# A change to a kernel

A Trainium2 kernel in raw Bass. Each change is traced through the code before it is run; then its result is given, and at the end why.

## The inputs

From the reference program:

~~~python
kernel_name = 'mk_recurrent_d1_jaxref_r8_2f2a8e'
~~~

The reference program's inputs, by name, type and shape:

~~~text
L0_attn_hidden_states: float32 [4, 256, 512]
L0_attn_W_in: float32 [2048, 512]
L0_attn_conv_w: float32 [1024, 4]
L0_attn_conv_b: float32 [1024]
L0_attn_Wx: float32 [64, 1024]
L0_attn_dt_ln_w: float32 [32]
L0_attn_b_ln_w: float32 [16]
L0_attn_c_ln_w: float32 [16]
L0_attn_Wdt: float32 [1024, 32]
L0_attn_dt_bias: float32 [1024]
L0_attn_A: float32 [1024, 16]
L0_attn_D_param: float32 [1024]
L0_attn_W_out: float32 [512, 1024]
L0_ffn_gate_w: float32 [8, 512]
L0_ffn_gate_b: float32 [8]
L0_ffn_expert_w: float32 [8, 512, 512]
L0_ffn_expert_b: float32 [8, 512]
~~~

## The kernel

This version passes the check below. Parts that the changes do not touch are left out, as marked.

~~~python
import concourse.bass as bass
from concourse import mybir
from contextlib import ExitStack
F32 = mybir.dt.float32
U32 = mybir.dt.uint32
ALU = mybir.AluOpType
ACT = mybir.ActivationFunctionType
AX = mybir.AxisListType
P = 128
BATCHES, STEPS, HID = 4, 256, 512
CHAN, STATES, TAPS, RANK = 1024, 16, 4, 32
SSM = RANK + 2 * STATES
EXPERTS = 8
TOKENS = BATCHES * STEPS
TT = TOKENS // P
TB = STEPS // P
KT = HID // P
JT = CHAN // P
UNITS = BATCHES * JT
NC = 4
CH = STATES // NC
CW = NC * STEPS
CHUNKS = UNITS * CH
GJ = 4
GW = TB * CHAN // GJ
ETILES = TT + EXPERTS - 1
SLOTS = ETILES * P
LN_EPS, RMS_EPS = 1e-5, 1e-6
PAIRS = UNITS // 2
BP = JT // 2
R_STATE, R_U, R_DELTA, R_YD = 6, 12, 4, 16
POOLED = 1
PRODUCT_AHEAD = 3
B_LOAD_AT = (27, 27, 29, 30)
C_ID, C_TRI, C_ONE = 0, P, 2 * P
C_GRP = 3 * P
C_IOTA = C_GRP + SSM
C_IOTA8 = C_IOTA + EXPERTS
C_STEP = C_IOTA8 + EXPERTS
C_TILE = C_STEP + EXPERTS
C_MASK = C_TILE + ETILES
C_ALL = C_MASK + EXPERTS * TT
V_TAP, V_CB, V_DTB, V_D, V_A = 0, TAPS, TAPS + 1, TAPS + 2, TAPS + 3
V_ALL = V_A + STATES
SUM = 2
U_AT = ((), (2, 4, 9, 20), (0, 3, 6, 19), (3, 15, 17, 18))
G_AT = ((3, 4), (6, 8, 11, 19), (1, 4, 10, 18), (4, 6, 13, 17))
X_AT = (0, 23, 22, 22)
SILU_AT = (6, 23, 21, 21)
E_AT = (13, 15, 18, 21, 25, 27, 30, 31, 34, 39, 42, 45, 48, 52, 56)
O_AT = ((60, 65, 74, 75), (84, 87, 90, 101), (107, 113, 119, 121))
GATHER_AT, SILU_ROWS_AT = (58, 79, 100), (62, 85, 105)
LAST_O_AT = (116, 125)
AFTER = dict(TA=1, UA=2, UC=2, GA=1, XA=1, EV=1, BA=1, OM=2,
             XS=1, XM=1, XR=2, XP=2, XN=3)
BEFORE = dict(D=8, DX=7, DE=6, DP=6, DW=5, DM=3)
XT_BEFORE, Y_AFTER, B_AFTER = 2, 1, 2
ROUTE_AT = (3, 3, 4, 4)
SCATTER_AT, SCATTER_EVERY = 5, 1
FIRST = ("XM", "XS", "UA", "FG", "OL", "E", "DP", "T", "XN", "G", "UC", "OM", "XR", "XP", "D", "XT", "X",
         "CH", "B", "LG", "U", "BL", "RT", "RO", "TA", "DE", "DW", "RP", "OF", "GA", "SC", "OA", "O", "DX", "SU",
         "OP", "LN", "XA", "Y", "BA", "BE", "DM", "EV", "OQ")
LAST = CHUNKS + SUM + Y_AFTER + 2
def timetable():
    at = {q: [] for q in range(-1, LAST + 1)}
    def put(q, *task):
        at[q].append(task)
    at[-1] = [("LN", 0), ("LN", 1), ("LF", 0), ("LF", 1), ("T", 0), ("T", 1), ("TA", 0), ("TA", 1),
              ("LN", 2), ("LN", 3), ("LF", 2), ("LF", 3),
              ("U", 0), ("UA", 0), ("UC", 0), ("U", 1), ("UA", 1), ("UC", 1), ("SU", 0),
              ("U", 2), ("UA", 2), ("UC", 2), ("SU", 1), ("U", 3), ("UA", 3), ("UC", 3), ("SU", 2), ("SU", 3),
              ("LN", 4), ("LN", 5), ("LF", 4), ("LF", 5), ("X", 0), ("XS", 0), ("XM", 0), ("XR", 0), ("G", 0, 0),
              ("XP", 0), ("GA", 0, 0), ("XN", 0), ("LN", 6), ("LN", 7), ("LF", 6),
              ("D", 0), ("BB", 0), ("DX", 0), ("DP", 0), ("DW", 0), ("DM", 0)]
    at[0] = [("T", 2), ("TA", 2), ("T", 3), ("LG", 0), ("LG", 1), ("LF", 7), ("TA", 3), ("G", 0, 1), ("T", 4), ("TA", 4), ("GA", 0, 1), ("T", 5), ("TA", 5),
             ("LG", 2), ("T", 6), ("TA", 6), ("T", 7), ("TA", 7), ("LG", 3), ("LG", 4)]
    at[1] = [("LG", 5)]
    at[2] = [("LG", 6), ("LG", 7)]
    for i in range(UNITS):
        put(CH * (i + 1) + SUM - 1 + Y_AFTER, "Y", i)
    for p in range(PAIRS):
        base = 2 * CH * p
        if p:
            for stage, steps in BEFORE.items():
                put(base - steps, stage, p)
        if p < PAIRS - 1:
            put(base + 2 * CH + SUM + B_AFTER, "B", p)
            put(base + 2 * CH + SUM + B_AFTER + AFTER["BA"], "BA", p)
    for b in range(BATCHES):
        base = max(b - 1, 0) * CH * JT
        for n, r in enumerate(U_AT[b]):
            p = BP * b + n
            put(base + r, "U", p)
            put(base + r + AFTER["UA"], "UA", p)
            put(base + r + AFTER["UC"], "UC", p)
        for n, r in enumerate(G_AT[b]):
            g = GJ - len(G_AT[b]) + n
            put(base + r, "G", b, g)
            put(base + r + AFTER["GA"], "GA", b, g)
        if b:
            for n in range(BP):
                put(base + SILU_AT[b], "SU", BP * b + n)
            put(base + X_AT[b], "X", b)
            for stage in ("XS", "XM", "XR", "XP", "XN"):
                put(base + X_AT[b] + AFTER[stage], stage, b)
        put(base + SILU_AT[b], "SG", b)
# ... lines 107 to 127 left out
        put(q, "BL", h)
        put(q + 1, "BE", h)
    put(end - 2, "OQ")
    put(end + 1, "OL")
    put(end + 2, "OF")
    for tt in range(TB):
        put(LAST_O_AT[tt], "OP", tt)
    for q in range(1, LAST + 1):
        at[q].sort(key=lambda t: FIRST.index("SU" if t[0] in ("SG", "SF") else t[0]))
    return at
TIMES = timetable()
PLAN = [(q, TIMES[q]) for q in range(-1, LAST + 1)]
ORDER = [t for _, ts in PLAN for t in ts]
PE_KINDS = ("T", "U", "X", "XM", "D", "G", "RT", "XT", "E", "B", "O", "OP")
JOBS = [t for t in ORDER if t[0] in PE_KINDS]
SPARE_BANKS = {("U", 2): "wp", ("U", 3): "yp"}
WARM = (3, 1)
BANK, BEFORE_IN_BANK, _had = {}, {}, [None, None]
for _t in JOBS:
    if _t in SPARE_BANKS:
        continue
    _b = 1 - BANK[("OP", 0)] if ("OP", 0) in BANK else len(BANK) % 2
    BANK[_t], BEFORE_IN_BANK[_t], _had[_b] = _b, _had[_b], _t
def pooled(q):
    return q >= CH and q % CH == POOLED
def b_loads(b, c):
    return 16 * (b if c == 0 else b + 1)
def on_vector(chunks):
    return chunks - on_gpsimd(chunks)
def on_gpsimd(chunks):
    return sum(map(pooled, range(chunks)))
def ordinal(task):
    return [t for t in ORDER if t[0] == task[0]].index(task)
def ssm_moe_program(nc, x, w_u, w_g, chan, w_x, w_dt, norm_w, gate_b, gate_w, exp_w, exp_b, w_out, consts, out):
    xs = nc.dram_tensor("tokens_by_expert", (SLOTS, HID), F32, kind="Internal").ap()
    ys = nc.dram_tensor("expert_rows", (SLOTS, HID), F32, kind="Internal").ap()
    bc = nc.dram_tensor("bc_by_state", (BATCHES, 2 * STATES * STEPS), F32, kind="Internal").ap()
    ctx = ExitStack()
    with ctx:
        def sb(name, shape, dt=F32):
            return ctx.enter_context(nc.sbuf_tensor(name, shape, dt))
        def pb(name, shape):
            return ctx.enter_context(nc.psum_tensor(name, shape, F32))
        def sem(name):
            return ctx.enter_context(nc.semaphore(name))
# ... lines 173 to 189 left out
        spx = sb("spx", [P, 2 * STEPS])
# ... lines 191 to 210 left out
        NE = EXPERTS * TT
        at, scratch = 0, {}
# ... lines 213 to 220 left out
        dA = [pb(f"dA{s}", [P, CW]) for s in range(2)]
        wp = pb("wp", [P, 2 * STEPS])
        yp = pb("yp", [P, 2 * STEPS])
# ... lines 224 to 238 left out
        s_out = [sem(f"s_out{t}") for t in range(TB)]
        exp_done, wb_done, pb_done, scan_done, cm_done, nsum_done = (sem(n) for n in (
            "exp_done", "wb_done", "pb_done", "scan_done", "cm_done", "nsum_done"))
        filled = {n: sem(f"filled_{n}") for n in PE_KINDS + ("LG", "BL", "OQ", "OL")}
        freed = {n: sem(f"freed_{n}") for n in PE_KINDS[:-1] + ("LG", "BL")}
        cleared, zeroed, const_half = sem("cleared"), sem("zeroed"), sem("const_half")
        var_done, rstd_done, xn_done = sem("var_done"), sem("rstd_done"), sem("xn_done")
        ua_done, tap_done = sem("ua_done"), sem("tap_done")
        silu_u, silu_g, silu_f, ud_done = sem("silu_u"), sem("silu_g"), sem("silu_f"), sem("ud_done")
        sq_done, ms_done = sem("sq_done"), sem("ms_done")
        rms_log, rms_done = sem("rms_log"), sem("rms_done")
        spx_done, spe_done, spl_done = sem("spx_done"), sem("spe_done"), sem("spl_done")
        dt_half, abs_half, relu_half, exp_half, log_half, delta_half, w_half = (sem(n) for n in (
            "dt_half", "abs_half", "relu_half", "exp_half", "log_half", "delta_half", "w_half"))
        b_spread, b_copied = sem("b_spread"), sem("b_copied")
        delta_done, w_done, wp_done = sem("delta_done"), sem("w_done"), sem("wp_done")
        y_taken = sem("y_taken")
        oneh_done, routed = sem("oneh_done"), sem("routed")
        out_done, tail_mul, tail_done, chain = sem("out_done"), sem("tail_mul"), sem("tail_done"), sem("chain")
        block = ctx.enter_context(nc.Block())
        def state(q):
            return st[:, q % R_STATE, :].rearrange("p (n t) -> p n t", n=NC)
        def bank(task):
            if task in SPARE_BANKS:
                return {"wp": wp, "yp": yp}[SPARE_BANKS[task]]
            return mp[BANK[task]]
        def pair(ring, p, size):
            at = 2 * p % size
            return ring[:, at:at + 2, :].rearrange("p u t -> p (u t)")
        last_pair = wp[:, 0:STEPS], dA[0][:, 0:STEPS]
        def rows_of(b, tt):
            return fg[:, tt, :] if b < 2 else gt[:, 0, b - 2, tt * HID:(tt + 1) * HID]
        @block.sync
        def _(sp):
            def x_tile(t):
                return x[t * P:(t + 1) * P, :]
            for t in range(2):
                sp.dma_start(xn[:, t, :], x_tile(t)).then_inc(l_x[t], 16)
            for j in range(JT):
                sp.dma_start(wu[:, j, :, :], w_u[:, j, :, :]).then_inc(l_wu[j], 16)
                if j in (1, 3, 4):
                    t = {1: 2, 3: 3, 4: 4}[j]
                    sp.dma_start(xn[:, t, :], x_tile(t)).then_inc(l_x[t], 16)
            for t in range(5, TT):
                sp.dma_start(xn[:, t, :], x_tile(t)).then_inc(l_x[t], 16)
            sp.dma_start(wg[:, :, :], w_g).then_inc(l_wg, 16)
            def store_bc(b):
                sp.wait_ge(freed["XM"], b + 1)
                sp.dma_start(bc[b].rearrange("(s t) -> s t", t=STEPS), nt[RANK:SSM, :]).then_inc(s_bc, 16)
            def load_bc(b, c, which):
                sp.wait_ge(s_bc, 16 * (b + 1))
                last = CH * JT * b - CH + c
                if which == 0:
# ... lines 292 to 295 left out
                    src = bc[b, c * CW:(c + 1) * CW]
                    sp.dma_start(bb[:, c * CW:(c + 1) * CW], src.partition_broadcast(P)).then_inc(l_b[c], 16)
                else:
                    if b:
                        sp.wait_ge(cm_done, last + 1)
                    src = bc[b, (CH + c) * CW:(CH + c + 1) * CW]
                    sp.dma_start(cb[:, c * CW:(c + 1) * CW], src.partition_broadcast(P)).then_inc(l_c[c], 16)
            def load_expert_tokens(k):
                if k == 0:
                    sp.wait_ge(s_scat, 16 * TT)
                if k >= 2:
                    sp.wait_ge(filled["XT"], k - 1)
                sp.dma_start(xg[:, k % 2, :], xs[k * P:(k + 1) * P, :]).then_inc(l_xg[k % 2], 16)
            def load_expert_weights(k):
                s = k % 2
                if k == 0:
                    sp.wait_ge(s_scat, 16 * TT)
                    sp.wait_ge(freed["T"], TT)
                if k >= 2:
                    sp.wait_ge(filled["E"], k - 1)
                    sp.wait_ge(freed["E"], k - 1)
                e = sp.value_load(ek[0:1, k:k + 1], min_val=0, max_val=EXPERTS - 1)
                sp.dma_start(ew[:, s, :, :], exp_w[bass.ds(e, 1), :, :, :].rearrange("o p k h -> (o p) k h")).then_inc(l_e[s], 16)
                sp.dma_start(ebr[:, s, :], exp_b[bass.ds(e, 1), :].broadcast_to([P, HID])).then_inc(l_e[s], 16)
            def store_expert_tile(k):
                sp.wait_ge(freed["E"], k + 1)
                sp.dma_start(ys[k * P:(k + 1) * P, :], yr[:, :]).then_inc(s_ys, 16)
            def load_residual(b, tt):
                if b:
                    sp.wait_ge(s_out[tt], 16 * b)
                else:
                    sp.wait_ge(s_zero, 16)
                sp.dma_start(xr[:, tt, :], x_tile(TB * b + tt)).then_inc(l_xr[tt], 16)
# ... lines 329 to 331 left out
            for q, tasks in PLAN[1:]:
# ... lines 333 to 338 left out
                for t in tasks:
# ... lines 340 to 351 left out
                    if t[0] == "EV":
# ... lines 353 to 355 left out
                        if t[1] == ETILES - 1:
                            sp.wait_ge(filled["E"], ETILES)
                            sp.dma_start(wo, w_out).then_inc(l_wo, 16)
                    if t[0] == "OA":
# ... lines 360 to 376 left out
        def _(pool):
            pool.memset(half[:, :], -0.5).then_inc(const_half, 1)
            pool.wait_ge(const_half, 1)
            def product(q):
                i, c = divmod(q, CH)
                pool.wait_ge(l_b[c], b_loads(i // JT, c))
                pool.wait_ge(w_done, i // 2 + 1)
                if q >= R_STATE:
                    pool.wait_ge(nsum_done, q - R_STATE + 1)
                nc.gpsimd.tensor_tensor(state(q), wsb[:, (i % 2) * STEPS:(i % 2 + 1) * STEPS].unsqueeze(1).broadcast_to([P, NC, STEPS]),
                                        bb[:, c * CW:(c + 1) * CW].rearrange("p (n t) -> p n t", n=NC),
                                        ALU.mult).then_inc(pb_done, 1)
            for q, tasks in PLAN:
# ... lines 390 to 401 left out
                for t in tasks:
# ... lines 403 to 406 left out
                    if t[0] == "DP":
                        p = t[1]
                        if p == 0:
                            pool.wait_ge(log_half, 1)
                            pool.wait_ge(relu_half, 1)
                            nc.gpsimd.tensor_tensor(dl[:, 0, :], dl[:, 0, :], spx[:, 0:STEPS], ALU.add).then_inc(delta_half, 1)
                            pool.wait_ge(spl_done, 1)
                            pool.wait_ge(freed["D"], 1)
                            nc.gpsimd.tensor_tensor(dl[:, 1, :], dl[:, 1, :], spx[:, STEPS:2 * STEPS], ALU.add).then_inc(delta_done, 1)
                            continue
                        pool.wait_ge(spl_done, p + 1)
                        pool.wait_ge(freed["D"], p + 1)
                        d = pair(dl, p, R_DELTA)
                        nc.gpsimd.tensor_tensor(d, d, spx[:, :], ALU.add).then_inc(delta_done, 1)
                    if t[0] == "DW":
                        p = t[1]
# ... lines 423 to 433 left out
                    if t[0] == "SC":
                        if t[1] == 0:
                            pool.wait_ge(routed, 1)
                            pool.wait_ge(s_zero, 16)
                            pool.wait_ge(xn_done, TT)
                        pool.indirect_dma_start(xs, bass.IndirectOffsetOnAxis(ap=slot[:, t[1]:t[1] + 1], axis=0),
                                                xn[:, t[1], :], None).then_inc(s_scat, 16)
# ... lines 441 to 463 left out
        def _(act):
# ... lines 465 to 473 left out
            def exps(q):
                i, c = divmod(q, CH)
                j = i % JT
                if q < 2:
                    act.wait_ge(cleared, q + 1)
                if q == 0:
                    act.wait_ge(delta_half, 1)
                elif c == 0:
                    act.wait_ge(delta_done, i // 2 + 1)
                if q >= 2:
                    act.wait_ge(scan_done, q - 1)
                for n in range(NC):
                    at = V_A + NC * c + n
                    last = nc.scalar.activation(dA[q % 2][:, n * STEPS + 1:(n + 1) * STEPS], dl[:, i % R_DELTA, 1:STEPS],
                                                ACT.Exp, scale=ch[:, j, at:at + 1])
                last.then_inc(exp_done, 1)
            def skip(i):
                act.wait_ge(silu_u, i // 2 + 1)
                if i >= 2:
                    act.wait_ge(nsum_done, CH * (i - 2) + 1)
                j = i % JT
                nc.scalar.activation(ud[:, i % 2, :], ur[:, i % R_U, :], ACT.Copy,
                                     scale=ch[:, j, V_D:V_D + 1]).then_inc(ud_done, 1)
            def softplus_half(h, m, abs_done, relu_done, exp_done, log_done):
                s = spx[:, h * STEPS:(h + 1) * STEPS]
                nc.scalar.activation(s, m, ACT.Abs, bias=ch[:, h, V_DTB:V_DTB + 1]).then_inc(abs_done, 1)
                nc.scalar.activation(dl[:, h, :], m, ACT.Relu, bias=ch[:, h, V_DTB:V_DTB + 1]).then_inc(relu_done, 1)
                act.wait_ge(abs_done, 1)
                nc.scalar.activation(s, s, ACT.Exp, scale=-1.0).then_inc(exp_done, 1)
                act.wait_ge(exp_done, 1)
                nc.scalar.activation(s, s, ACT.Ln, bias=1.0).then_inc(log_done, 1)
            def softplus_first_half():
                act.wait_ge(dt_half, 1)
                softplus_half(0, bank(("D", 0))[:, 0:STEPS], abs_half, relu_half, exp_half, log_half)
            def softplus_second_half():
                act.wait_ge(filled["D"], 1)
                softplus_half(1, yp[:, 0:STEPS], spx_done, freed["D"], spe_done, spl_done)
            def table(name):
                nc.scalar.preload_act_table_set(name)
            silus = ("SU", "SG", "SF")
            for q, tasks in PLAN:
                if 0 <= q < CHUNKS:
                    if q == 0:
                        exps(0)
                        softplus_second_half()
                    if q + 1 < CHUNKS:
                        exps(q + 1)
                        if q == 0:
                            skip(0)
                        if (q + 1) % CH == 0:
                            skip((q + 1) // CH)
                for at, t in enumerate(tasks):
                    n = ordinal(t)
                    if t == ("DX", 0):
                        softplus_first_half()
                        continue
                    if q >= 0 and t[0] in silus and (not at or tasks[at - 1][0] not in silus):
                        table("silu_and_others")
                    job = {"TA": "T", "UA": "U", "XS": "X", "GA": "G", "XA": "XT", "BA": "B", "DX": "D"}.get(t[0])
                    if job:
                        act.wait_ge(filled[job], n + 1)
                        m = bank((job,) + t[1:])
                    if t[0] == "TA":
                        nc.scalar.activation(xnt[:, :, t[1] * P:(t[1] + 1) * P],
                                             m[:, 0:KT * P].rearrange("p (k c) -> p k c", k=KT), ACT.Copy
                                             ).then_inc(freed["T"], 1)
                    if t[0] == "UA":
                        p = t[1]
                        if p >= R_U // 2:
# ... lines 543 to 546 left out
                            act.wait_ge(ud_done, 2 * before + 2)
                            act.wait_ge(filled["X"], before // BP + 1)
                        for h in range(2):
                            j = (2 * p + h) % JT
# ... lines 551 to 554 left out
                    if t[0] == "XS":
                        b = t[1]
                        if b >= 1:
                            act.wait_ge(freed["XM"], b)
                            act.wait_ge(filled["D"], BP * b)
                            act.wait_ge(s_bc, 16 * b)
                        nc.scalar.activation(sq[:, :], m[0:SSM, 0:STEPS], ACT.Square).then_inc(sq_done, 1)
# ... lines 562 to 574 left out
                    if t[0] == "XA":
                        if n:
                            act.wait_ge(filled["E"], n)
                        nc.scalar.activation(xgt[:, :, :], m[:, 0:KT * P].rearrange("p (k c) -> p k c", k=KT),
                                             ACT.Copy).then_inc(freed["XT"], 1)
                    if t[0] == "BA":
                        p = t[1]
                        if 2 * p >= R_YD:
                            act.wait_ge(filled["O"], 2 * TB * (p // BP - 1))
                        nc.scalar.activation(pair(yd, p, R_YD), m[:, 0:2 * STEPS], ACT.Copy).then_inc(freed["B"], 1)
                    if t[0] == "BE":
                        act.wait_ge(filled["BL"], t[1] + 1)
                        nc.scalar.activation(yd[:, (UNITS - 2 + t[1]) % R_YD, :], last_pair[t[1]], ACT.Copy
                                             ).then_inc(freed["BL"], 1)
# ... lines 589 to 606 left out
                    if t[0] == "DX":
                        p = t[1]
                        if p >= R_DELTA // 2:
                            act.wait_ge(exp_done, 2 * CH * (p - 1))
                            act.wait_ge(w_done, p - 1)
                        if p:
                            act.wait_ge(delta_done, p)
                        for func in (ACT.Abs, ACT.Relu):
                            for h in range(2):
                                j = (2 * p + h) % JT
                                o = spx[:, h * STEPS:(h + 1) * STEPS] if func == ACT.Abs else dl[:, (2 * p + h) % R_DELTA, :]
                                last = nc.scalar.activation(o, m[:, h * STEPS:(h + 1) * STEPS], func,
                                                            bias=ch[:, j, V_DTB:V_DTB + 1])
                            if func == ACT.Abs:
                                last.then_inc(spx_done, 1)
                        last.then_inc(freed["D"], 1)
                    if t[0] == "DM" and t[1]:
                        p = t[1]
                        act.wait_ge(w_done, p + 1)
                        act.wait_ge(wb_done, on_vector(2 * CH * p))
                        nc.scalar.activation(wp[:, :], wsb[:, :], ACT.Copy).then_inc(wp_done, 1)
                    if t[0] == "DE":
                        p = t[1]
                        act.wait_ge(spx_done, p + 1)
                        nc.scalar.activation(spx[:, :], spx[:, :], ACT.Exp, scale=-1.0).then_inc(spe_done, 1)
                        act.wait_ge(spe_done, p + 1)
                        nc.scalar.activation(spx[:, :], spx[:, :], ACT.Ln, bias=1.0).then_inc(spl_done, 1)
        @block.vector
        def _(dve):
            links = [0]
            def link(ins):
                links[0] += 1
                ins.then_inc(chain, 1)
                dve.wait_ge(chain, links[0])
            nc.vector.memset(xr[:, 0, :], 0.0).then_inc(zeroed, 1)
            for s in range(2):
                last = nc.vector.memset(dA[s][:, 0:CW].rearrange("p (n t) -> p n t", n=NC)[:, :, 0:1], 0.0)
            last.then_inc(cleared, 1)
            def product(q):
                i, c = divmod(q, CH)
                if q // (CH * JT) == 0 and c == 0:
                    dve.wait_ge(b_copied, 1)
                else:
                    dve.wait_ge(l_b[c], b_loads(i // JT, c))
                if i == 0:
                    dve.wait_ge(w_half, 1)
                else:
                    dve.wait_ge(wp_done, i // 2 + 1)
                if q >= R_STATE:
                    dve.wait_ge(nsum_done, q - R_STATE + 1)
                nc.vector.tensor_tensor(state(q), wp[:, (i % 2) * STEPS:(i % 2 + 1) * STEPS].unsqueeze(1).broadcast_to([P, NC, STEPS]),
                                        bb[:, c * CW:(c + 1) * CW].rearrange("p (n t) -> p n t", n=NC),
                                        ALU.mult).then_inc(wb_done, 1)
            def scan(q):
                dve.wait_ge(exp_done, q + 1)
                if pooled(q):
                    dve.wait_ge(pb_done, on_gpsimd(q + 1))
                else:
                    dve.wait_ge(wb_done, on_vector(q + 1))
                nc.vector.tensor_tensor_scan(st[:, q % R_STATE, :], dA[q % 2][:, :], st[:, q % R_STATE, :], 0.0,
                                             ALU.mult, ALU.add).then_inc(scan_done, 1)
            def layernorm(t):
                dve.wait_ge(l_x[t], 16)
                link(nc.vector.bn_stats(stats[:, t, :], xn[:, t, :]))
                link(nc.vector.bn_aggr(mv[:, t, :], stats[:, t, :]))
                nc.vector.tensor_scalar(mv[:, t, 1:2], mv[:, t, 1:2], LN_EPS, None, ALU.add).then_inc(var_done, 1)
            def normalise(t):
                dve.wait_ge(rstd_done, t + 1)
                nc.vector.tensor_scalar(xn[:, t, :], xn[:, t, :], mv[:, t, 0:1], rstd[:, t:t + 1],
                                        ALU.subtract, ALU.mult).then_inc(xn_done, 1)
# ... lines 677 to 690 left out
            def choose(m):
                def v(a):
                    return a[:, :].rearrange("p (t e) -> p t e", e=EXPERTS)
                def by_expert(a):
                    return a.unsqueeze(1).broadcast_to([P, TT, EXPERTS])
                def by_tile(a):
                    return a.unsqueeze(2).broadcast_to([P, TT, EXPERTS])
                nc.vector.tensor_tensor(v(lg), m[:, 0:NE].rearrange("p (t e) -> p t e", e=EXPERTS),
                                        by_expert(rw[:, :]), ALU.add).then_inc(freed["LG"], 1)
                dve.wait_ge(freed["LG"], 1)
                link(nc.vector.tensor_reduce(s8[:, 0, :], v(lg), AX.X, ALU.max))
                link(nc.vector.tensor_tensor(v(eq), v(lg), by_tile(s8[:, 0, :]), ALU.is_equal))
# ... lines 703 to 708 left out
            def route(m):
# ... lines 710 to 717 left out
                count = inc[:, :].rearrange(et, e=EXPERTS)[:, :, TT - 1:TT].broadcast_to([P, EXPERTS, TT])
                steps = cst[:, C_STEP:C_STEP + TT].unsqueeze(1).broadcast_to([P, EXPERTS, TT])
                link(nc.vector.tensor_tensor(eq[:, :].rearrange(et, e=EXPERTS), count, steps, ALU.is_gt))
                link(nc.vector.tensor_reduce(s8[:, 2, :], eq[:, :].rearrange(et, e=EXPERTS), AX.X, ALU.add))
# ... lines 722 to 725 left out
            def place():
                te = "p (t e) -> p t e"
                rank = eq[:, :].rearrange(te, e=EXPERTS)
                link(nc.vector.tensor_tensor(rank, cnt[:, 0:NE].rearrange(te, e=EXPERTS),
                                             tot[:, :].rearrange("p (e t) -> p t e", e=EXPERTS), ALU.add))
                link(nc.vector.tensor_tensor(rank, rank, s8[:, 4, :].unsqueeze(1).broadcast_to([P, TT, EXPERTS]), ALU.add))
                link(nc.vector.tensor_tensor(eq[:, :], eq[:, :], oneh[:, :], ALU.mult))
                link(nc.vector.tensor_reduce(s8[:, 5, :], rank, AX.X, ALU.add))
                link(nc.vector.tensor_copy(slot[:, :], s8[:, 5, :]))
                cmp = big[:, :].rearrange("p (k e) -> p k e", e=EXPERTS)
                link(nc.vector.tensor_tensor(cmp, s8[:, 3, :].unsqueeze(1).broadcast_to([P, ETILES, EXPERTS]),
                                             cst[:, C_TILE:C_TILE + ETILES].unsqueeze(2).broadcast_to([P, ETILES, EXPERTS]),
                                             ALU.is_le))
                link(nc.vector.tensor_reduce(lg[:, 0:ETILES], cmp, AX.X, ALU.add))
                nc.vector.tensor_scalar(ek[:, :], lg[:, 0:ETILES], float(EXPERTS - 1), None, ALU.min).then_inc(routed, 1)
            def copy_first_b():
                dve.wait_ge(b_spread, 1)
                nc.vector.tensor_copy(bb[:, 0:CW], dA[1][:, :]).then_inc(b_copied, 1)
                dve.wait_ge(b_copied, 1)
                nc.vector.memset(dA[1][:, :].rearrange("p (n t) -> p n t", n=NC)[:, :, 0:1], 0.0).then_inc(cleared, 1)
            def first_w(unit, delta, done):
                dve.wait_ge(delta, 1)
                dve.wait_ge(silu_u, 1)
                dve.wait_ge(freed["U"], 3)
                nc.vector.tensor_tensor(wp[:, unit * STEPS:(unit + 1) * STEPS], dl[:, unit, :], ur[:, unit, :],
                                        ALU.mult).then_inc(done, 1)
            for q, tasks in PLAN:
                if 0 <= q < CHUNKS:
                    if q == 0:
                        product(0)
                    scan(q)
                    if q == 0:
                        product(1)
                        first_w(1, delta_done, wp_done)
                    if q + 2 < CHUNKS and not pooled(q + 2):
                        product(q + 2)
                for t in tasks:
                    n = ordinal(t)
                    job = {"UC": "U", "XR": "XM", "RO": "RT", "EV": "E", "OM": "O"}.get(t[0])
                    if job:
                        dve.wait_ge(filled[job], n + 1)
                        m = bank((job,) + t[1:])
                    if t[0] == "LN":
                        layernorm(t[1])
                    if t[0] == "LF":
                        normalise(t[1])
                    if t[0] == "BB":
                        copy_first_b()
                    if t[0] == "UC":
                        if n == 0:
                            dve.wait_ge(l_ch, 16)
                        conv(n, m)
                    if t[0] == "XR":
                        nc.vector.tensor_scalar(sq[:, :], m[0:SSM, 0:STEPS], RMS_EPS, None, ALU.add).then_inc(ms_done, 1)
                    if t[0] == "XN":
                        if n == 0:
                            dve.wait_ge(l_lnw, 16)
                            link(nc.vector.tensor_scalar(lnw[:, :], lnw[:, :], -0.5, None, ALU.mult))
                        dve.wait_ge(rms_done, n + 1)
                        dve.wait_ge(freed["X"], n + 1)
                        m = bank(("XM", t[1]))
                        r = m[0:SSM, STEPS:2 * STEPS]
                        link(nc.vector.scalar_tensor_tensor(out=r, in0=m[0:SSM, 0:STEPS], scalar=RMS_EPS, in1=sq,
# ... lines 789 to 791 left out
                        nc.vector.scalar_tensor_tensor(out=nt[:, :], in0=r, scalar=lnw[:, 0:1], in1=nt[:, :],
                                                       op0=ALU.mult, op1=ALU.mult).then_inc(freed["XM"], 1)
                    if t[0] == "CH":
                        dve.wait_ge(l_cst, 16)
                        dve.wait_ge(l_rw, 16)
                        dve.wait_ge(filled["LG"], TT)
                        choose(logits)
                    if t[0] == "RO":
# ... lines 800 to 804 left out
                    if t[0] == "Y":
# ... lines 806 to 809 left out
                        if i >= 2:
                            dve.wait_ge(filled["B"], i // 2)
                        nc.vector.tensor_tensor(ygt[:, i % 2, :, :], ysum, gt[:, b % 2, :, j * P:(j + 1) * P],
                                                ALU.mult).then_inc(y_taken, 1)
# ... lines 814 to 824 left out
                    if t[0] == "OF":
                        dve.wait_ge(filled["OL"], 1)
                        dve.wait_ge(silu_f, 3)
                        for tt in range(TB):
                            f = rows_of(BATCHES - 1, tt)
                            nc.vector.tensor_tensor(f, bank(("OP", tt))[:, 0:HID], f, ALU.mult).then_inc(tail_mul, 1)
                        dve.wait_ge(tail_mul, TB)
                        dve.wait_ge(l_xr[1], 16 * BATCHES)
                        nc.vector.tensor_tensor(xr[:, 1, :], xr[:, 1, :], f, ALU.add).then_inc(tail_done, 1)
        @block.tensor
        def _(pe):
            def mm(o, l, r, start, stop):
                return nc.tensor.matmul(o, l, r, start=start, stop=stop, skip_group_check=True)
            def flip(o, src, start=True, stop=True):
                return nc.tensor.matmul(o, src, ident, is_transpose=True, start=start, stop=stop, skip_group_check=True)
            def sum_states(q):
                i, c = divmod(q, CH)
                if c == 0:
                    pe.wait_ge(ud_done, i + 1)
                    if i:
                        pe.wait_ge(y_taken, i)
                    else:
                        pe.wait_ge(freed["LG"], 1)
                    for tt in range(TB):
                        flip(ysum[:, tt, :], ud[:, i % 2, tt * P:(tt + 1) * P], start=(tt == 0), stop=False)
                pe.wait_ge(cm_done, q + 1)
                for n in range(NC):
                    for tt in range(TB):
                        at = n * STEPS + tt * P
                        last = flip(ysum[:, tt, :], st[:, q % R_STATE, at:at + P], start=False,
                                    stop=(c == CH - 1 and n == NC - 1))
                last.then_inc(nsum_done, 1)
            def warm(count):
                for _ in range(count):
                    mm(yp[:, 0:2 * P], ident, cst[:, 0:2 * P], True, True)
            pe.wait_ge(l_cst, 16)
            warm(WARM[0])
            for q, tasks in PLAN:
                sum_last = (q - SUM) % CH == 0
                if not sum_last and 0 <= q - SUM < CHUNKS:
                    sum_states(q - SUM)
                for t in tasks:
                    if t[0] == "BB":
                        pe.wait_ge(cleared, 1)
                        for n in range(NC):
                            row = cst[0:SSM, C_ID + RANK + n:C_ID + RANK + n + 1].broadcast_to([SSM, P])
                            last = mm(dA[1][:, n * STEPS:(n + 1) * STEPS], row, nt[:, :], True, True)
                        last.then_inc(b_spread, 1)
                        continue
                    if t[0] not in filled:
                        continue
                    n = ordinal(t)
                    if t in BANK:
                        before = BEFORE_IN_BANK[t]
                        if before:
                            pe.wait_ge(freed[before[0]], ordinal(before) + 1)
                        m = bank(t)
                    if t in SPARE_BANKS:
                        m = bank(t)
                    if t[0] == "T":
                        pe.wait_ge(xn_done, n + 1)
# ... lines 886 to 900 left out
                    if t[0] == "X":
# ... lines 902 to 904 left out
                        for j in range(JT):
                            if j % 2 == 0:
                                pe.wait_ge(silu_u, BP * b + j // 2 + 1)
                            last = mm(m[0:SSM, 0:STEPS], wx[:, j, :], ur[:, (JT * b + j) % R_U, :], j == 0, j == JT - 1)
                    if t[0] == "XM":
                        pe.wait_ge(sq_done, n + 1)
                        last = mm(m[0:SSM, 0:STEPS], cst[0:SSM, C_GRP:C_GRP + SSM], sq[:, :], True, True)
                    if t[0] == "D":
                        p = t[1]
                        b = p // BP
                        if n == 0:
                            pe.wait_ge(l_wdt, 16)
                        pe.wait_ge(freed["XM"], b + 1)
                        for h in range(2):
                            j = (2 * p + h) % JT
                            if p == 0 and h:
                                last.then_inc(dt_half, 1)
                                pe.wait_ge(freed["U"], BP)
                                m = yp[:, :]
                            o = m[:, 0:STEPS] if p == 0 else m[:, h * STEPS:(h + 1) * STEPS]
                            last = mm(o, wdt[:, j * P:(j + 1) * P], nt[0:RANK, :], True, True)
                    if t[0] == "G":
                        _, b, g = t
                        if n == 0:
                            pe.wait_ge(l_wg, 16)
                        tt, col = divmod(g * GW, CHAN)
                        at = (TB * b + tt) * P
                        pe.wait_ge(freed["T"], TB * (b + 1))
                        for k in range(KT):
                            last = mm(m[:, 0:GW], xnt[:, k, at:at + P], wg[:, k, col:col + GW], k == 0, k == KT - 1)
                    if t[0] == "LG":
                        tt = t[1]
                        if n == 0:
                            pe.wait_ge(l_gw, 16)
                            pe.wait_ge(freed["D"], 1)
                        pe.wait_ge(freed["T"], tt + 1)
                        for k in range(KT):
                            last = mm(logits[:, tt * EXPERTS:(tt + 1) * EXPERTS], xnt[:, k, tt * P:(tt + 1) * P], gw[:, k, :],
                                      k == 0, k == KT - 1)
                    if t[0] == "RT":
                        pe.wait_ge(oneh_done, 1)
                        mm(m[:, 0:NE], cst[:, C_TRI:C_TRI + P], oneh[:, :], True, True)
                        last = mm(m[:, NE:2 * NE], cst[:, C_ONE:C_ONE + P], oneh[:, :], True, True)
                    if t[0] == "XT":
                        pe.wait_ge(l_xg[n % 2], 16 * (n // 2 + 1))
                        for k in range(KT):
                            last = flip(m[:, k * P:(k + 1) * P], xg[:, n % 2, k * P:(k + 1) * P])
                    if t[0] == "E":
                        pe.wait_ge(freed["XT"], n + 1)
                        pe.wait_ge(l_e[n % 2], 32 * (n // 2 + 1))
                        for k in range(KT):
                            last = mm(m[:, 0:HID], xgt[:, k, :], ew[:, n % 2, k, :], k == 0, k == KT - 1)
                    if t[0] == "B":
                        p = t[1]
                        pe.wait_ge(y_taken, 2 * p + 2)
                        for h in range(2):
                            for tt in range(TB):
                                at = h * STEPS + tt * P
                                last = flip(m[:, at:at + P], ygt[:, h, tt, :])
                    if t[0] == "O":
                        _, b, tt, h = t
# ... lines 966 to 980 left out
                    if t[0] in ("OP", "OQ", "OL"):
# ... lines 982 to 990 left out
                        for tt, tiles in parts:
                            for j in tiles:
                                last = mm(bank(("OP", tt))[:, 0:HID],
                                          yd[:, (JT * (BATCHES - 1) + j) % R_YD, tt * P:(tt + 1) * P],
                                          wo[:, j, :], j == 0, j == JT - 1)
                    last.then_inc(filled[t[0]], 1)
                if sum_last and 0 <= q - SUM < CHUNKS:
                    sum_states(q - SUM)
# ... lines 999 to 1012 left out
def kernel(**inputs):
# ... lines 1014 to 1017 left out
    def tiled(a, tiles):
        return a.reshape(tiles, P, -1).transpose(1, 0, 2)
# ... lines 1020 to 1039 left out
    args = [nc.dram_tensor(k, v.shape, mybir.dt.from_np(v.dtype), kind="ExternalInput").ap() for k, v in arrays.items()]
    out = nc.dram_tensor("out", (TOKENS, HID), F32, kind="ExternalOutput").ap()
# ... lines 1042 to 1045 left out
~~~

## The check

Each version is built for the chip and then run in the instruction-level simulator with its race detector on. The run must end, and the outputs must be finite and agree with the reference within bounds. A version can fail by a data race, a semaphore race, a deadlock, NaN or inf, wrong values, a read of memory that it has not written, or a refusal by the build. The simulator fills memory that was never written with NaN and refuses most reads of bytes that still belong to an earlier tile.

## Change 1, to the kernel above

~~~diff
--- before.py
+++ after.py
@@ -68,14 +68,15 @@
     at[-1] = [("LN", 0), ("LN", 1), ("LF", 0), ("LF", 1), ("T", 0), ("T", 1), ("TA", 0), ("TA", 1),
               ("LN", 2), ("LN", 3), ("LF", 2), ("LF", 3),
               ("U", 0), ("UA", 0), ("UC", 0), ("U", 1), ("UA", 1), ("UC", 1), ("SU", 0),
-              ("U", 2), ("UA", 2), ("UC", 2), ("SU", 1), ("U", 3), ("UA", 3), ("UC", 3), ("SU", 2), ("SU", 3),
-              ("LN", 4), ("LN", 5), ("LF", 4), ("LF", 5), ("X", 0), ("XS", 0), ("XM", 0), ("XR", 0), ("G", 0, 0),
-              ("XP", 0), ("GA", 0, 0), ("XN", 0), ("LN", 6), ("LN", 7), ("LF", 6),
+              ("U", 2), ("UA", 2), ("UC", 2), ("SU", 1), ("U", 3), ("UA", 3), ("UC", 3), ("T", 2), ("T", 3), ("SU", 2),
+              ("TA", 2), ("TA", 3), ("SU", 3),
+              ("LN", 4), ("LN", 5), ("LF", 4), ("LF", 5), ("X", 0), ("XS", 0), ("XM", 0), ("XR", 0),
+              ("T", 4), ("T", 5), ("LG", 0), ("LG", 1),
+              ("XP", 0), ("TA", 4), ("TA", 5), ("XN", 0), ("LN", 6), ("LN", 7), ("LF", 6), ("CL", 0),
               ("D", 0), ("BB", 0), ("DX", 0), ("DP", 0), ("DW", 0), ("DM", 0)]
-    at[0] = [("T", 2), ("TA", 2), ("T", 3), ("LG", 0), ("LG", 1), ("LF", 7), ("TA", 3), ("G", 0, 1), ("T", 4), ("TA", 4), ("GA", 0, 1), ("T", 5), ("TA", 5),
-             ("LG", 2), ("T", 6), ("TA", 6), ("T", 7), ("TA", 7), ("LG", 3), ("LG", 4)]
-    at[1] = [("LG", 5)]
-    at[2] = [("LG", 6), ("LG", 7)]
+    at[0] = [("T", 6), ("TA", 6), ("LG", 2), ("LG", 3), ("LG", 4), ("LG", 5), ("LG", 6), ("T", 7), ("TA", 7), ("G", 0, 0)]
+    at[1] = [("GA", 0, 0), ("LG", 7), ("G", 0, 1)]
+    at[2] = [("GA", 0, 1)]
     for i in range(UNITS):
         put(CH * (i + 1) + SUM - 1 + Y_AFTER, "Y", i)
     for p in range(PAIRS):
@@ -140,7 +141,7 @@
 ORDER = [t for _, ts in PLAN for t in ts]
 PE_KINDS = ("T", "U", "X", "XM", "D", "G", "RT", "XT", "E", "B", "O", "OP")
 JOBS = [t for t in ORDER if t[0] in PE_KINDS]
-SPARE_BANKS = {("U", 2): "wp", ("U", 3): "yp"}
+SPARE_BANKS = {("U", 2): "yp", ("U", 3): "wp", ("T", 2): "dA0 low", ("T", 3): "dA0 high", ("T", 5): "dA1 low"}
 WARM = (3, 1)
 BANK, BEFORE_IN_BANK, _had = {}, {}, [None, None]
 for _t in JOBS:
@@ -260,7 +261,8 @@
             return st[:, q % R_STATE, :].rearrange("p (n t) -> p n t", n=NC)
         def bank(task):
             if task in SPARE_BANKS:
-                return {"wp": wp, "yp": yp}[SPARE_BANKS[task]]
+                return {"wp": wp, "yp": yp, "dA0 low": dA[0][:, 0:2 * STEPS], "dA0 high": dA[0][:, 2 * STEPS:4 * STEPS],
+                        "dA1 low": dA[1][:, 0:2 * STEPS]}[SPARE_BANKS[task]]
             return mp[BANK[task]]
         def pair(ring, p, size):
             at = 2 * p % size
@@ -494,20 +496,24 @@
                 j = i % JT
                 nc.scalar.activation(ud[:, i % 2, :], ur[:, i % R_U, :], ACT.Copy,
                                      scale=ch[:, j, V_D:V_D + 1]).then_inc(ud_done, 1)
-            def softplus_half(h, m, abs_done, relu_done, exp_done, log_done):
+            def softplus_in(h, m, abs_done, relu_done):
                 s = spx[:, h * STEPS:(h + 1) * STEPS]
                 nc.scalar.activation(s, m, ACT.Abs, bias=ch[:, h, V_DTB:V_DTB + 1]).then_inc(abs_done, 1)
                 nc.scalar.activation(dl[:, h, :], m, ACT.Relu, bias=ch[:, h, V_DTB:V_DTB + 1]).then_inc(relu_done, 1)
+            def softplus_out(h, abs_done, exp_done, log_done):
+                s = spx[:, h * STEPS:(h + 1) * STEPS]
                 act.wait_ge(abs_done, 1)
                 nc.scalar.activation(s, s, ACT.Exp, scale=-1.0).then_inc(exp_done, 1)
                 act.wait_ge(exp_done, 1)
                 nc.scalar.activation(s, s, ACT.Ln, bias=1.0).then_inc(log_done, 1)
             def softplus_first_half():
                 act.wait_ge(dt_half, 1)
-                softplus_half(0, bank(("D", 0))[:, 0:STEPS], abs_half, relu_half, exp_half, log_half)
+                softplus_in(0, bank(("D", 0))[:, 0:STEPS], abs_half, relu_half)
+                softplus_out(0, abs_half, exp_half, log_half)
+                act.wait_ge(filled["D"], 1)
+                softplus_in(1, wp[:, 0:STEPS], spx_done, freed["D"])
             def softplus_second_half():
-                act.wait_ge(filled["D"], 1)
-                softplus_half(1, yp[:, 0:STEPS], spx_done, freed["D"], spe_done, spl_done)
+                softplus_out(1, spx_done, spe_done, spl_done)
             def table(name):
                 nc.scalar.preload_act_table_set(name)
             silus = ("SU", "SG", "SF")
@@ -639,9 +645,8 @@
                 ins.then_inc(chain, 1)
                 dve.wait_ge(chain, links[0])
             nc.vector.memset(xr[:, 0, :], 0.0).then_inc(zeroed, 1)
-            for s in range(2):
-                last = nc.vector.memset(dA[s][:, 0:CW].rearrange("p (n t) -> p n t", n=NC)[:, :, 0:1], 0.0)
-            last.then_inc(cleared, 1)
+            def clear(s):
+                nc.vector.memset(dA[s][:, :].rearrange("p (n t) -> p n t", n=NC)[:, :, 0:1], 0.0).then_inc(cleared, 1)
             def product(q):
                 i, c = divmod(q, CH)
                 if q // (CH * JT) == 0 and c == 0:
@@ -742,11 +747,11 @@
                 dve.wait_ge(b_spread, 1)
                 nc.vector.tensor_copy(bb[:, 0:CW], dA[1][:, :]).then_inc(b_copied, 1)
                 dve.wait_ge(b_copied, 1)
-                nc.vector.memset(dA[1][:, :].rearrange("p (n t) -> p n t", n=NC)[:, :, 0:1], 0.0).then_inc(cleared, 1)
+                clear(1)
             def first_w(unit, delta, done):
                 dve.wait_ge(delta, 1)
                 dve.wait_ge(silu_u, 1)
-                dve.wait_ge(freed["U"], 3)
+                dve.wait_ge(freed["D"], 1)
                 nc.vector.tensor_tensor(wp[:, unit * STEPS:(unit + 1) * STEPS], dl[:, unit, :], ur[:, unit, :],
                                         ALU.mult).then_inc(done, 1)
             for q, tasks in PLAN:
@@ -755,6 +760,7 @@
                         product(0)
                     scan(q)
                     if q == 0:
+                        normalise(TT - 1)
                         product(1)
                         first_w(1, delta_done, wp_done)
                     if q + 2 < CHUNKS and not pooled(q + 2):
@@ -769,6 +775,9 @@
                         layernorm(t[1])
                     if t[0] == "LF":
                         normalise(t[1])
+                    if t[0] == "CL":
+                        dve.wait_ge(freed["T"], 4)
+                        clear(0)
                     if t[0] == "BB":
                         copy_first_b()
                     if t[0] == "UC":
@@ -865,7 +874,7 @@
                     sum_states(q - SUM)
                 for t in tasks:
                     if t[0] == "BB":
-                        pe.wait_ge(cleared, 1)
+                        pe.wait_ge(freed["T"], 6)
                         for n in range(NC):
                             row = cst[0:SSM, C_ID + RANK + n:C_ID + RANK + n + 1].broadcast_to([SSM, P])
                             last = mm(dA[1][:, n * STEPS:(n + 1) * STEPS], row, nt[:, :], True, True)
@@ -920,7 +929,7 @@
                             if p == 0 and h:
                                 last.then_inc(dt_half, 1)
                                 pe.wait_ge(freed["U"], BP)
-                                m = yp[:, :]
+                                m = wp[:, :]
                             o = m[:, 0:STEPS] if p == 0 else m[:, h * STEPS:(h + 1) * STEPS]
                             last = mm(o, wdt[:, j * P:(j + 1) * P], nt[0:RANK, :], True, True)
                     if t[0] == "G":
@@ -936,7 +945,7 @@
                         tt = t[1]
                         if n == 0:
                             pe.wait_ge(l_gw, 16)
-                            pe.wait_ge(freed["D"], 1)
+                            pe.wait_ge(freed["U"], 3)
                         pe.wait_ge(freed["T"], tt + 1)
                         for k in range(KT):
                             last = mm(logits[:, tt * EXPERTS:(tt + 1) * EXPERTS], xnt[:, k, tt * P:(tt + 1) * P], gw[:, k, :],
~~~

### Trace

1. The diff in order.
   - `timetable`: T2, T3, T4, T5, LG0, LG1 and a new task `("CL", 0)` move into `at[-1]`. G(0,0) and G(0,1) and their copies move to q=0..2. LF7 leaves the tables.
   - `SPARE_BANKS`: U2 goes to `yp`, U3 to `wp`, T2/T3 to the halves of `dA[0]`, T5 to the low half of `dA[1]`.
   - `bank()`: the matching slices.
   - Softplus is split. The second half's Abs/Relu now run in DX0 from `wp`, and its Exp/Ln run at q=0.
   - The initial memsets become `clear(s)`. `clear(0)` runs at CL and `clear(1)` after the BB copy.
   - `first_w` waits on `freed["D"]`, and `normalise(TT - 1)` follows `scan(0)`.
   - PE: BB waits for `freed["T"]` 6, D0's second half goes to `wp`, and LG0 waits for `freed["U"]` 3.

2. Can the new task break the tables? `FIRST` has no "CL", so `FIRST.index("CL")` would raise. The sort covers `range(1, LAST + 1)` only, and CL sits in `at[-1]`, which is never sorted. PE skips it through `if t[0] not in filled: continue`. ACT's printed branches ignore it.

3. Bank assignment by hand, spares skipped: T0→0, T1→1, U0→0, U1→1, X0→0, XM0→1, T4→0, D0→1, T6→0, T7→1, G(0,0)→0, G(0,1)→1, U4→0, G(0,2)→1. The old list had 15 non-spare jobs before U4 and the new one has 12, so later parity flips. Every later user goes through `bank(t)` and `BEFORE_IN_BANK`, and the OP rule is relative (`1 - BANK[("OP", 0)]`), so the flip is harmless in the printed lines.

4. T2 and T3 in `dA[0]`. 1024 fp32 is 4096 bytes, two banks, and each T writes 512 columns, one bank. There is no earlier writer now that the opening memset is gone. TA2 may read the low bank while PE writes the high one. The Trainium skill's PSUM page calls collisions per bank and quadrant, so these do not meet. `clear(0)` follows `dve.wait_ge(freed["T"], 4)`. ACT's TA order is 0,1,2,3,4,5, so 4 means that TA3 has finished. `exps(0)` waits for `cleared` 1, and the only DVE increments are CL's, then BB's. The accesses to `dA[0]` are chained.

5. T5 in the low half of `dA[1]`. BB's four matmuls overwrite it after `pe.wait_ge(freed["T"], 6)`, which is TA5. DVE copies after `b_spread`, then waits for `b_copied`, then `clear(1)` raises `cleared` to 2. `exps(1)` asks for exactly 2. Column 0 of all four blocks is zeroed before `scan(1)`, and the other columns come from exps. No unwritten element remains in either buffer.

6. U2 in `yp`, then the logits. The allocation of `logits` and `ysum` is left out. The old wait on `freed["D"]` fits storage in `yp`. U2 is the third U, so `freed["U"]` 3 releases `yp`. D0 no longer touches `yp`. `warm(WARM[0])` precedes everything. The place of the second warm is in left-out lines and is not guessed at.

7. U3, D0, then W in `wp`. PE waits for `freed["U"]` 4 before `m = wp[:, :]`, and `o = m[:, 0:STEPS]` is what ACT reads as `wp[:, 0:STEPS]` after `filled["D"]` 1. Could DVE overwrite it early? `first_w` waits for `freed["D"]` 1, incremented by the Relu that reads `wp` last. ScalarE is strict FIFO, so the preceding Abs is covered too. The call for unit 0 is in left-out lines, but any call carries that wait. U3's readers are covered through U→PE→D→ACT.

8. D0's first half in bank 1. `before` is XM0, and `freed["XM"]` 1 comes from XN's last instruction. T7 reuses bank 1 after `freed["D"]` 1, later on ACT than both reads of the first half. T4 in bank 0 waits for `freed["X"]` 1; its increment is in left-out lines, but the printed `XN` waits on the same count. T6 waits for `freed["T"]` 5 and G(0,0) for 7. Each names the right reader.

9. Softplus counts. ACT at DX0: `dt_half`, half 0 completely, `filled["D"]` 1, then Abs into `spx` high (`spx_done` 1) and Relu into `dl[:, 1, :]` (`freed["D"]` 1). At q=0, after `exps(0)`, `softplus_out(1, spx_done, ...)` waits for 1, then `spe_done` 1 and `spl_done` 1. Pool's DP0 waits for `log_half` and `relu_half`, gives `delta_half`, then waits for `spl_done` 1. Of these counts `exps(0)` needs only `delta_half`, so no cycle arises there.

10. Deadlock trace over at[-1].
   - PE: T0, T1, U0..U3, T2, T3, X, XM, T4, T5, LG0, LG1, D0, BB.
   - T3 needs `xn_done` 4, and LF3 precedes UC0 on DVE. T5 needs 6, and LF5 precedes XR. T4 needs ACT's release of X, which comes before TA4 on ACT.
   - ACT then runs XP, TA4, TA5, DX0, all fed by earlier PE jobs. XN needs no later PE job. CL needs TA3. BB needs D0, which needs XN and UA/UC3.
   - LG0 also needs `l_gw`. Its load is in left-out lines; nothing printed makes it depend on later work.

11. q=0. DVE runs `product(0)`, `scan(0)`, `normalise(7)`, `product(1)`, `first_w(1)`, `product(2)`. `normalise(7)` waits for `rstd_done` 8; its increment is in left-out lines, but LN7 itself has not moved. PE runs T6 (`xn_done` 7), LG2..LG6, T7 (`xn_done` 8), G(0,0). LG6 needs `freed["T"]` 7, TA6. On ACT, TA6 comes after `exps(1)`, which needs `cleared` 2 and `delta_half` transitively, not T7. T7 needs `scan(0)`, which needs `exps(0)` and `product(0)` only. The chain ends.

12. q=1 and 2. The sort gives G(0,1), LG7, ..., GA(0,0). LG7 waits for `freed["T"]` 8, TA7 at q=0. U4 at q=2 waits for `freed["G"]` 1, given at q=1. G(0,2) at q=3 waits for 2, given by GA(0,1) at q=2. The ordinals of G and GA agree. CH's wait for all eight LG is met earlier than before, and `sum_states(0)` follows q=2's tasks because `(2 - 2) % 4 == 0`.

13. Values. xn is complete before SC (`xn_done` TT). Logits columns are disjoint, and each LG runs its four k steps together, so `first_mm` clearing the bank's bits never interrupts an open group. BB's matmuls are all single, with start True. The q=0 gate tiles are read no earlier than SG at q=6, after GA(0,3) at q=5.

14. Weighing: no fault follows from the printed lines. The riskiest new access is D0's second half in `wp`, next to U3 and `first_w`. It is closed by `pe.wait_ge(freed["U"], BP)` before and `dve.wait_ge(freed["D"], 1)` after. The remaining doubt lies in the unseen second warm and the `l_gw` load. The forecast is that the version passes.

Verdict before the run: it passes the check (chance of passing: 85 in 100).

### Result

The version passed the check. It also gave the right result on a Trainium2 chip.

## Why change 1 passed

A near version deadlocked:

~~~text
DeadlockException: Deadlock detected!
simulate(): machine quiescent with 7 timeline(s) still parked — deadlock:
  Core 0: ACT waits for PE, PE waits for ACT.
  Core 0: ACT is stuck at I-1391 (Activation, kernel.py:543): filled_T (Sem159) is 7 and must be >= 8. PE I-4155 (Matmult, kernel.py:847) would add 1, but comes 4 instructions after I-4151, where PE is stuck.
  Core 0: PE is stuck at I-4151 (EventSemaphore, just before kernel.py:847): freed_G (Sem180) is 0 and must be >= 1. ACT I-1393 (Activation, kernel.py:579) would add 1, but comes 1 instruction after I-1391, where ACT is stuck; 15 more instructions would add to it.
[cut]
~~~

From that version to this one:

~~~diff
--- before.py
+++ after.py
@@ -75,6 +75,6 @@
               ("XP", 0), ("TA", 4), ("TA", 5), ("XN", 0), ("LN", 6), ("LN", 7), ("LF", 6), ("CL", 0),
               ("D", 0), ("BB", 0), ("DX", 0), ("DP", 0), ("DW", 0), ("DM", 0)]
-    at[0] = [("T", 6), ("TA", 6), ("LF", 7), ("LG", 2), ("LG", 3), ("LG", 4), ("LG", 5), ("G", 0, 0)]
-    at[1] = [("GA", 0, 0), ("T", 7), ("TA", 7), ("LG", 6), ("LG", 7), ("G", 0, 1)]
+    at[0] = [("T", 6), ("TA", 6), ("LG", 2), ("LG", 3), ("LG", 4), ("LG", 5), ("LG", 6), ("T", 7), ("TA", 7), ("G", 0, 0)]
+    at[1] = [("GA", 0, 0), ("LG", 7), ("G", 0, 1)]
     at[2] = [("GA", 0, 1)]
     for i in range(UNITS):
@@ -761,4 +761,5 @@
                     scan(q)
                     if q == 0:
+                        normalise(TT - 1)
                         product(1)
                         first_w(1, delta_done, wp_done)
~~~

The hazard is the order of T7 and G(0,0) in the two shared banks. The printed loop also puts D for pair 1 at q=0: `base - steps` is 8 - 8.

In the near version the non-spare jobs run T6→0, G(0,0)→1, D1→0, T7→1, so T7 waits for `freed["G"]` 1. At q=1 the sort by `FIRST` puts "TA" before "GA". ACT therefore waits at I-1391 for `filled_T` 8 ahead of the copy at I-1393. PE is stuck at I-4151 on `freed_G` 1, ahead of I-4155, which would fill T7.

In the passing version the unsorted `at[0]` lists `("T", 7), ("TA", 7), ("G", 0, 0)`. The map becomes T6→0, T7→1, G(0,0)→0, D1→1, G(0,1)→0. T7 follows D0 and waits for `freed["D"]` 1, which DX0 gives earlier on ACT. TA7 then needs no gate copy. `("GA", 0, 0)` at q=1 frees bank 0 for G(0,1).

The rule comes from the code (`BEFORE_IN_BANK` and the sort), and the message confirms it. `normalise(TT - 1)` right after `scan(0)` supplies `xn_done` 8 before `product(1)` and `first_w`. A version with the new task order and LF7 in its old place was not run.

The trace in hindsight. Steps 8 and 11 decided it: T7 waits for D0's release, and its input comes after `scan(0)` with no cycle.

Step 3 is false: "G(0,1)→1, U4→0, G(0,2)→1" omits D1. The values are G(0,1)→0, U4→1, G(0,2)→0. Its "15" and "12" jobs before U4 are 16 and 13.

Step 12 is false: "U4 at q=2 waits for `freed["G"]` 1". It waits for `freed["D"]` 2. It also misses that G(0,1) waits for `freed["G"]` 1.

Step 11's list of PE jobs at q=0 is incomplete: D1 follows G(0,0) there and waits for `freed["T"]` 8, which TA7 gives at q=0.

Steps 6, 8, 10 and 11 rested partly on left-out lines. The pass settles the doubts about the second warm and the `l_gw` load for this version.

To carry over. When tasks move in a timetable that also assigns alternating PSUM banks, rebuild the whole job list, including tasks added by loops. Then check that each job's bank predecessor is released before the consumer engine waits for that job, using the sorted order.
